# A change to a kernel

A Trainium2 kernel in raw Bass. Each change is traced through the code before it is run; then its result is given, and at the end why.

## The inputs

From the reference program:

~~~python
kernel_name = 'mk_xattn_seq_d1_seqx_r8_93e95c'
~~~

The reference program's inputs, by name, type and shape:

~~~text
x: float32 [16, 256, 128]
ctx_1024: float32 [16, 64, 128]
mask_BxSxS2_bk0: bool [16, 256, 64]
L0_xattn_qn_w: float32 [128]
L0_xattn_qn_b: float32 [128]
L0_xattn_cn_w: float32 [128]
L0_xattn_cn_b: float32 [128]
L0_xattn_n2_w: float32 [128]
L0_xattn_n2_b: float32 [128]
L0_xattn_q_w: float32 [128, 128]
L0_xattn_kv_w: float32 [128, 256]
L0_xattn_proj_w: float32 [128, 128]
L0_xattn_proj_b: float32 [128]
L0_xattn_fc1_w: float32 [128, 512]
L0_xattn_fc1_b: float32 [512]
L0_xattn_fc2_w: float32 [512, 128]
L0_xattn_fc2_b: float32 [128]
~~~

## The kernel

This version passes the check below.

~~~python
from contextlib import ExitStack
import numpy as np
import concourse.bass as bass
from concourse import mybir
F32 = mybir.dt.float32
F32R = mybir.dt.float32r
BF16 = mybir.dt.bfloat16
ALU = mybir.AluOpType
ACT = mybir.ActivationFunctionType
AX = mybir.AxisListType
P = 128
B, N, M, C = 16, 256, 64, 128
H = 16
D = C // H
HID = 4 * C
EPS = 1e-5
SCALE = float(D) ** -0.5
BIG = float(2.0 ** 96)
G = 4
HG = H // G
R = HG * D
TB = N // P
NT = B * TB
NC = B * M // P
XC = (0, 6, 16, NT)
NPAIR = H // 2
RX, RM = R, R + 2 * H
KH = HID // P
CH = 4
NCH = NT // CH
NA = NT - 2 * CH
WQ, WK, WV, WP, W1, W2 = 0, C, 2 * C, 3 * C, 4 * C, 4 * C + HID
WCOLS = W2 + HID
def ds(start, size):
    return bass.ds(start, size)
def xattn_block(nc, x, ctx_in, mask, mask_t, weights, vecs, rows, ident_in, identb_in, hsel_in, vsel_in,
                rsel_in, ident_m_in, out):
    stack = ExitStack()
    with stack:
        def sb(name, shape, dt):
            return stack.enter_context(nc.sbuf_tensor(name, shape, dt))
        def sem(name):
            return stack.enter_context(nc.semaphore(name))
        bank = [stack.enter_context(nc.psum_tensor(f"bank{n}", [P, 512], F32)) for n in range(8)]
        w = sb("w", [P, WCOLS], F32)
        vec = sb("vec", [P, 6 + KH], F32)
        row = sb("row", [P, 2, C], F32)
        ident = sb("ident", [P, P], F32)
        identb = sb("identb", [P, P], BF16)
        hsel = sb("hsel", [P, HG], F32)
        vsel = sb("vsel", [P, 2, R], F32)
        ident_m = sb("ident_m", [P, M], F32)
        rsel = sb("rsel", [P, NPAIR, P], F32R)
        xs = sb("xs", [P, NT, C], F32)
        x1 = sb("x1", [P, NT, C], F32)
        wq = sb("wq", [P, C], F32)
        wk = sb("wk", [P, C], F32)
        wv = sb("wv", [P, C], F32)
        w1 = sb("w1", [P, HID], F32)
        w1hl = sb("w1hl", [P, 2, HID], F32R)
        b1 = sb("b1", [P, KH], F32)
        pb = sb("pb", [P, C], F32)
        fold = sb("fold", [P, 2, P], F32)
        fcol = sb("fcol", [P, 3], F32)
        ones = sb("ones", [P, P], F32)
        cs = sb("cs", [P, NC, C], F32)
        cn = sb("cn", [P, NC, C], F32)
        ct = sb("ct", [P, B, 2, M], F32)
        khl = sb("khl", [P, 2, B * M], F32R)
        ks = sb("ks", [P, G, B * M], F32R)
        vraw = sb("vraw", [P, B, C], F32)
        mkw = sb("mkw", [P, NT, M // 4], mybir.dt.int32)
        mk = mkw[:, :, :].bitcast(mybir.dt.uint8)
        mktw = sb("mktw", [P, B // 2 * N // 4], mybir.dt.int32)
        mkt = mktw[:, :].bitcast(mybir.dt.uint8)
        maskt = sb("maskt", [P, B // 2, N], F32R)
        allm = sb("allm", [P, NT], F32)
        NS, N0 = NC + NT, NC + XC[1]
        stats = sb("stats", [P, NS, 6], F32)
        sa = sb("sa", [P, NS], F32)
        sd = sb("sd", [P, NS], F32)
        sq = sb("sq", [P, NS], F32)
        mean = sb("mean", [P, NS], F32)
        var = sb("var", [P, NS], F32)
        lnv = sb("lnv", [P, NS], F32)
        rseed = sb("rseed", [P, NS], F32)
        rstd = sb("rstd", [P, NS], F32)
        shift = sb("shift", [P, NS], F32)
        ln_done, nr_done, dr_done = sem("ln_done"), sem("nr_done"), sem("dr_done")
        stats2 = sb("stats2", [P, NT, 6], F32)
        xn = [sb(f"xn{p}", [P, TB, C], F32) for p in range(2)]
        xt = sb("xt", [P, N], F32)
        qhl = [sb(f"qhl{p}", [P, 2, N], F32R) for p in range(2)]
        qs = [sb(f"qs{p}", [P, G, N], F32R) for p in range(4)]
        kbd = [sb(f"kbd{p}", [P, G, HG, M], F32R) for p in range(2)]
        vbd = [sb(f"vbd{p}", [P, G, 2, R], F32) for p in range(2)]
        mc = [sb(f"mc{p}", [P, TB, P], BF16) for p in range(2)]
        qm = [sb(f"qm{p}", [P, G, N], F32R) for p in range(4)]
        km = [sb(f"km{p}", [P, G, HG, M], F32R) for p in range(2)]
        cmax = sb("cmax", [P, TB, H], F32)
        pt = [sb(f"pt{p}", [P, NPAIR, N], F32) for p in range(2)]
        lnd = sb("lnd", [P, N], F32)
        rden = sb("rden", [P, N], F32)
        nr = sb("nr", [P, N], F32)
        dr = sb("dr", [P, N], F32)
        on = [sb(f"on{p}", [P, N], F32) for p in range(2)]
        h2 = [sb(f"h2{p}", [P, CH, C], F32) for p in range(2)]
        hhl = [qs[p][:, :, :].rearrange("p (k a) n -> p k (a n)", k=2) for p in range(2)]
        gl = [pt[p][:, :, :].rearrange("p (k a) n -> p k (a n)", k=KH) for p in range(2)]
        x1b = [cs[:, CH * p:CH * p + CH, :] for p in range(2)]
        yo = [cn[:, CH * p:CH * p + CH, :] for p in range(2)]
        s_bank = bank[0:4]
        t_bank = bank[4:6]
        od = bank[6]
        misc = bank[7]
        ld_w, ld_f, ld_v, ld_c, ld_k, ld_t, ld_m = (
            sem("ld_w"), sem("ld_f"), sem("ld_v"), sem("ld_c"), sem("ld_k"), sem("ld_t"), sem("ld_m"))
        ld_x = [sem(f"ld_x{n}") for n in range(3)]
        dve = sem("dve_chain")
        wfold_in, qfold_mm, wready, bfold_mm, b1_done, bv_copied, pb_mm = (
            sem("wfold_in"), sem("qfold_mm"), sem("wready"), sem("bfold_mm"), sem("b1_done"),
            sem("bv_copied"), sem("pb_mm"))
        var_ready, lnv_done, seed_ready, scales_ready = (
            sem("var_ready"), sem("lnv_done"), sem("seed_ready"), sem("scales_ready"))
        cn_ready, ct_tr, ct_ready, ct_twice, k_mm, k_hi, k_split = (
            sem("cn_ready"), sem("ct_tr"), sem("ct_ready"), sem("ct_twice"), sem("k_mm"), sem("k_hi"), sem("k_split"))
        ks_loaded = [sem(f"ks_loaded{n}") for n in range(2)]
        v_mm, v_ready, mask_ready, pb_ready = sem("v_mm"), sem("v_ready"), sem("mask_ready"), sem("pb_ready")
        w1_done, w1_hi, w1_split = sem("w1_done"), sem("w1_hi"), sem("w1_split")
        xn_done, xt_tr, xt_done, q_mm, qhi_done, qlo_done = (
            sem("xn_done"), sem("xt_tr"), sem("xt_done"), sem("q_mm"), sem("qhi_done"), sem("qlo_done"))
        qs_loaded = [sem(f"qs_loaded{p}") for p in range(4)]
        qm_loaded = [sem(f"qm_loaded{p}") for p in range(4)]
        ld_i, ident_spread, zero_rows = sem("ld_i"), sem("ident_spread"), sem("zero_rows")
        zero_rsel, zero_km, ones_set = sem("zero_rsel"), sem("zero_km"), sem("ones_set")
        km_done, kbd_done, vbd_done, xb_done = sem("km_done"), sem("kbd_done"), sem("vbd_done"), sem("xb_done")
        s_mm, s_red, chi_done, clo_done, mct_tr, mct_done = (
            sem("s_mm"), sem("s_red"), sem("chi_done"), sem("clo_done"), sem("mct_tr"), sem("mct_done"))
        t_mm, exp_done, od_mm, rden_done, on_done, pj_mm, x1_done, st2_done = (
            sem("t_mm"), sem("exp_done"), sem("od_mm"), sem("rden_done"), sem("on_done"), sem("pj_mm"),
            sem("x1_done"), sem("st2_done"))
        h2_done, h2_tr, hhi_done, hlo_done, f1_mm, gelu_done, y_mm, y_done = (
            sem("h2_done"), sem("h2_tr"), sem("hhi_done"),
            sem("hlo_done"), sem("f1_mm"), sem("gelu_done"), sem("y_mm"), sem("y_done"))
        x1b_done = sem("x1b_done")
        yo_free = [sem("yo_free0"), sem("yo_free1")]
        block = stack.enter_context(nc.Block())
        def has(b):
            return not isinstance(b, int) or 0 <= b < B
        def hasc(j):
            return not isinstance(j, int) or 0 <= j < NCH
        def wait(eng, s, value):
            if not isinstance(value, int) or value > 0:
                eng.wait_ge(s, value)
        def value(eng, v):
            return v if isinstance(v, int) else eng.snap(v)
        def copy_mask(eng, b, turn):
            at, pair = M * (turn % 2), value(eng, (b - turn % 2) // 2)
            eng.dma_start(
                qm[turn][RM:P, :, :].bitcast(F32),
                maskt[at:at + M, ds(pair, 1), :].bitcast(F32).to_broadcast([M, G, N]))\
                .then_inc(qm_loaded[turn], 16)
        def steps(eng, step):
            for i in range(2):
                step(i, i)
            loops = (B - 5) // 4
            with eng.Fori(0, loops) as t:
                for e in range(2, 6):
                    step(4 * t + e, e % 4)
            for i in range(4 * loops + 2, B - 1):
                step(i, i % 4)
        def copied_slots(b, turn):
            return 16 * (b - turn) + 64
        def copied_for_max(b, turn):
            return 8 * (b - turn) + 32
        def chunk_steps(eng, step, first=0):
            for j in range(first, 2):
                step(j, j)
            with eng.Fori(0, 2) as t:
                step(2 * t + 2, 0)
                step(2 * t + 3, 1)
            for j in range(6, NCH + 1):
                step(j, j % 2)
        @block.sync
        def _(sp):
            for par in range(2):
                sp.sem_inc(yo_free[par], 16)
            xv = x.rearrange("b (t p) c -> p (b t) c", p=P)
            sp.dma_start(ident_m[RM:P, :], ident_m_in).then_inc(ld_i, 16)
            sp.dma_start(cs[:, :, :], ctx_in.rearrange("(u e) m c -> (e m) u c", e=2)).then_inc(ld_c, 16)
            sp.dma_start(xs[:, 0:XC[1], :], xv[:, 0:XC[1], :]).then_inc(ld_x[0], 16)
            sp.dma_start(vec[:, :], vecs).then_inc(ld_v, 16)
            sp.dma_start(ident[:, :], ident_in).then_inc(ld_v, 16)
            sp.dma_start(mkw[:, :, :], mask).then_inc(ld_k, 16)
            sp.dma_start(mktw[:, :], mask_t).then_inc(ld_t, 16)
            sp.dma_start(w[:, 0:W1], weights[:, 0:W1]).then_inc(ld_w, 16)
            sp.dma_start(xs[:, XC[1]:XC[2], :], xv[:, XC[1]:XC[2], :]).then_inc(ld_x[1], 16)
            sp.dma_start(w[:, W1:WCOLS], weights[:, W1:WCOLS]).then_inc(ld_f, 16)
            sp.dma_start(xs[:, XC[2]:XC[3], :], xv[:, XC[2]:XC[3], :]).then_inc(ld_x[2], 16)
            def key_slots(n):
                cols = slice(512 * n, 512 * n + 512)
                for part, done in enumerate((k_hi, k_split)):
                    sp.wait_ge(done, n + 1)
                    for s in (part, part + 2):
                        sp.dma_start(ks[R * s:R * s + R, :, cols].bitcast(F32), khl[:, part, cols].bitcast(F32))\
                          .then_inc(ks_loaded[n], 16)
            def slots(b, turn):
                for part, done in enumerate((qhi_done, qlo_done)):
                    sp.wait_ge(done, b + 1)
                    if part == 0:
                        sp.dma_start(qm[turn][0:R, :, :].bitcast(F32), qhl[turn % 2][:, 0, :].bitcast(F32))\
                          .then_inc(qm_loaded[turn], 16)
                    for s in range(2):
                        at = R * (2 * part + s)
                        sp.dma_start(qs[turn][at:at + R, :, :].bitcast(F32), qhl[turn % 2][:, part, :].bitcast(F32))\
                          .then_inc(qs_loaded[turn], 16)
            sp.wait_ge(zero_km, 2)
            def zero_place(turn):
                sp.dma_start(qm[turn][RX:RM, :, :].rearrange("p g n -> p (g n)").bitcast(F32),
                             km[0][RX:RM, :, :, :].rearrange("p g h m -> p (g h m)").bitcast(F32))\
                  .then_inc(zero_rows, 16)
            zero_place(0)
            zero_place(1)
            sp.wait_ge(mask_ready, 1)
            copy_mask(sp, 0, 0)
            copy_mask(sp, 1, 1)
            key_slots(0)
            slots(0, 0)
            slots(1, 1)
            for b in range(2, 4):
                zero_place(b)
                copy_mask(sp, b, b)
            key_slots(1)
            slots(2, 2)
            slots(3, 3)
            with sp.Fori(0, B // 4 - 1) as t:
                for e in range(4):
                    slots(4 * t + e + 4, e)
            ov = out.rearrange("b (t p) c -> p (b t) c", p=P)
            def store(j, par):
                first, ready = value(sp, CH * j), value(sp, j + 1)
                sp.wait_ge(y_done, ready)
                sp.dma_start(ov[:, ds(first, CH), :], yo[par][:, :, :]).then_inc(yo_free[par], 16)
            with sp.Fori(0, NCH // 2) as t:
                store(2 * t, 0)
                store(2 * t + 1, 1)
            for par in range(2):
                sp.wait_ge(yo_free[par], 16 * (NCH // 2) + 16)
        @block.gpsimd
        def _(pool):
            pool.dma_start(identb[:, :].bitcast(mybir.dt.uint16), identb_in).then_inc(ld_m, 16)
            pool.dma_start(row[:, :, :], rows.partition_broadcast(P)).then_inc(ld_m, 16)
            pool.dma_start(hsel[:, :], hsel_in).then_inc(ld_m, 16)
            pool.dma_start(vsel[:, :, :], vsel_in).then_inc(ld_m, 16)
            pool.dma_start(rsel[RX:RM, :, :], rsel_in.bitcast(F32R)).then_inc(ld_m, 16)
            pool.wait_ge(ld_f, 16)
            pool.wait_ge(ld_v, 32)
            nc.gpsimd.tensor_tensor(w1[:, :], w[:, W1:W1 + HID], vec[:, 4:5].to_broadcast([P, HID]), ALU.mult)\
                .then_inc(w1_done, 1)
            pool.wait_ge(ld_m, 80)
            def project_bias(b):
                nc.gpsimd.tensor_tensor(
                    x1[:, ds(TB * b, TB), :], xs[:, ds(TB * b, TB), :],
                    pb[:, :].unsqueeze(1).to_broadcast([P, TB, C]), ALU.add).then_inc(xb_done, 1)
            def k_for_max(b, par):
                nc.gpsimd.tensor_tensor(
                    km[par][0:R, :, :, :],
                    ks[0:R, :, ds(M * b, M)].bitcast(F32).unsqueeze(2).to_broadcast([R, G, HG, M]),
                    hsel[0:R, :].unsqueeze(1).unsqueeze(3).to_broadcast([R, G, HG, M]), ALU.mult)\
                    .then_inc(km_done, 1)
            def k_slots(b, par):
                nc.gpsimd.tensor_tensor(
                    kbd[par][:, :, :, :],
                    ks[:, :, ds(M * b, M)].bitcast(F32).unsqueeze(2).to_broadcast([P, G, HG, M]),
                    hsel[:, :].unsqueeze(1).unsqueeze(3).to_broadcast([P, G, HG, M]), ALU.mult)\
                    .then_inc(kbd_done, 1)
            def prepare(b, par):
                pool.wait_ge(t_mm, 4 * (b - 1))
                if not isinstance(b, int) or b + 1 < B:
                    k_for_max(b + 1, 1 - par)
                k_slots(b, par)
            def prepare_v(b, par):
                wait(pool, od_mm, b - 1)
                nc.gpsimd.tensor_tensor(
                    vbd[par][:, :, :, :],
                    vraw[:, ds(b, 1), :].rearrange("p o (q r) -> p (o q) r", q=G).unsqueeze(2)
                    .to_broadcast([P, G, 2, R]),
                    vsel[:, :, :].unsqueeze(1).to_broadcast([P, G, 2, R]), ALU.mult).then_inc(vbd_done, 1)
            pool.wait_ge(ks_loaded[0], 64)
            k_for_max(0, 0)
            k_for_max(1, 1)
            k_slots(0, 0)
            pool.wait_ge(s_mm, 4)
            k_for_max(2, 0)
            k_slots(1, 1)
            pool.wait_ge(w1_hi, 1)
            nc.gpsimd.tensor_tensor(w1hl[:, 1, :], w1[:, :], w1hl[:, 0, :].bitcast(F32), ALU.subtract)\
                .then_inc(w1_split, 1)
            pool.wait_ge(v_ready, 4)
            prepare_v(0, 0)
            pool.wait_ge(pb_ready, 1)
            for n in range(3):
                pool.wait_ge(ld_x[n], 16)
            project_bias(0)
            prepare(2, 0)
            prepare_v(1, 1)
            project_bias(1)
            pool.wait_ge(ks_loaded[1], 64)
            with pool.Fori(0, (B - 4) // 2) as t:
                prepare(2 * t + 3, 1)
                prepare_v(2 * t + 2, 0)
                project_bias(2 * t + 2)
                prepare(2 * t + 4, 0)
                prepare_v(2 * t + 3, 1)
                project_bias(2 * t + 3)
            prepare(B - 1, 1)
            prepare_v(B - 2, 0)
            project_bias(B - 2)
            prepare_v(B - 1, 1)
            project_bias(B - 1)
            def residual(j, par):
                pool.wait_ge(x1_done, B)
                wait(pool, y_done, j - 1)
                nc.gpsimd.tensor_tensor(
                    x1b[par][:, :, :], x1[:, ds(CH * j, CH), :],
                    row[:, 1:2, :].to_broadcast([P, CH, C]), ALU.add).then_inc(x1b_done, 1)
            residual(0, 0)
            residual(1, 1)
            with pool.Fori(0, NCH // 2 - 1) as t:
                residual(2 * t + 2, 0)
                residual(2 * t + 3, 1)
        @block.scalar
        def _(act):
            nc.scalar.preload_act_table_set("natural_log_exp_and_others")
            act.wait_ge(ld_i, 16)
            for every in (km[0][RM:P, :, :, :].rearrange("p g h m -> p (g h) m"),
                          km[1][RM:P, :, :, :].rearrange("p g h m -> p (g h) m"),
                          rsel[RM:P, :, :].rearrange("p j (e m) -> p (j e) m", m=M)):
                last = nc.scalar.activation(every, ident_m[RM:P, :].unsqueeze(1).to_broadcast([M, H, M]), ACT.Copy)
            last.then_inc(ident_spread, 1)
            def seeds(turn, at, n):
                act.wait_ge(var_ready, turn + 1)
                nc.scalar.activation(lnv[:, at:at + n], var[:, at:at + n], ACT.Ln).then_inc(lnv_done, 1)
                act.wait_ge(lnv_done, turn + 1)
                nc.scalar.activation(rseed[:, at:at + n], lnv[:, at:at + n], ACT.Exp, scale=-0.5)\
                    .then_inc(seed_ready, 1)
            def context_copied(n, e, done):
                nc.scalar.activation(ct[:, 8 * n:8 * n + 8, e, :],
                                     t_bank[n][:, :].rearrange("p (b m) -> p b m", m=M), ACT.Copy).then_inc(done, 1)
            def k_high(n):
                act.wait_ge(k_mm, n + 1)
                nc.scalar.activation(khl[:, 0, 512 * n:512 * n + 512], s_bank[n][:, :], ACT.Identity,
                                     bias=fcol[:, 1:2]).then_inc(k_hi, 1)
            def normalise(b, par):
                wait(act, xt_tr, b - 1)
                for t in range(TB):
                    last = nc.scalar.activation(
                        xn[par][:, t, :], xs[:, ds(TB * b + t, 1), :].squeeze(1), ACT.Identity,
                        bias=shift[:, ds(NC + TB * b + t, 1)], scale=rstd[:, ds(NC + TB * b + t, 1)])
                last.then_inc(xn_done, 1)
            def x_copied(b):
                act.wait_ge(xt_tr, b + 1)
                nc.scalar.activation(xt[:, :], misc[:, 0:N], ACT.Copy).then_inc(xt_done, 1)
            def q_high(b, turn):
                act.wait_ge(q_mm, b + 1)
                if not isinstance(b, int) or b >= 2:
                    before = (turn + 2) % 4
                    act.wait_ge(qs_loaded[before], copied_slots(b - 2, before))
                nc.scalar.activation(qhl[turn % 2][:, 0, :], misc[:, 0:N], ACT.Copy).then_inc(qhi_done, 1)
            def inverse(b, nd=od):
                act.wait_ge(od_mm, b + 1)
                if isinstance(b, int) and b >= B - 2:
                    act.wait_ge(on_done, b)
                nc.scalar.activation(lnd[:, :], nd[:, N:2 * N], ACT.Ln).then_inc(ln_done, 1)
                act.wait_ge(ln_done, b + 1)
                nc.scalar.activation(rden[:, :], lnd[:, :], ACT.Exp, scale=-1.0).then_inc(rden_done, 1)
            def mct_copied(b, turn):
                act.wait_ge(mct_tr, b + 1)
                nc.scalar.activation(qm[turn][RX:RM, 0, :], misc[RX:RM, 0:N // 2].bitcast(BF16), ACT.Copy)\
                    .then_inc(mct_done, 1)
            def mask_copied(b, turn):
                copy_mask(act, b, turn)
            seeds(0, 0, NC)
            act.wait_ge(ld_t, 16)
            nc.scalar.activation(maskt[:, :, :], mkt.rearrange("p (b n) -> p b n", n=N), ACT.Copy, scale=-BIG)\
                .then_inc(mask_ready, 1)
            act.wait_ge(ct_tr, 1)
            context_copied(0, 0, ct_ready)
            seeds(1, NC, XC[1])
            act.wait_ge(ct_tr, 2)
            context_copied(1, 0, ct_ready)
            act.wait_ge(scales_ready, 1)
            normalise(0, 0)
            act.wait_ge(wready, 3)
            k_high(0)
            x_copied(0)
            q_high(0, 0)
            normalise(1, 1)
            k_high(1)
            x_copied(1)
            q_high(1, 1)
            for n in range(2):
                context_copied(n, 1, ct_twice)
            normalise(2, 0)
            act.wait_ge(w1_done, 1)
            nc.scalar.activation(w1hl[:, 0, :], w1[:, :], ACT.Copy).then_inc(w1_hi, 1)
            def v_copied(n):
                act.wait_ge(v_mm, n + 1)
                nc.scalar.activation(vraw[:, 4 * n:4 * n + 4, :],
                                     t_bank[n % 2][:, :].rearrange("p (b c) -> p b c", c=C),
                                     ACT.Copy).then_inc(v_ready, 1)
            v_copied(0)
            x_copied(2)
            v_copied(1)
            q_high(2, 2)
            mct_copied(0, 0)
            v_copied(2)
            seeds(2, N0, NS - N0)
            v_copied(3)
            act.wait_ge(scales_ready, 2)
            def exps(b, k, par):
                if k == 0:
                    wait(act, od_mm, b - 1)
                act.wait_ge(t_mm, 4 * b + k + 1)
                nc.scalar.activation(pt[par][:, 2 * k:2 * k + 2, :],
                                     t_bank[k % 2][:, :].rearrange("p (j n) -> p j n", j=2),
                                     ACT.Exp, scale=SCALE).then_inc(exp_done, 1)
            def step(i, turn):
                par = turn % 2
                if has(i + 3):
                    normalise(i + 3, 1 - par)
                if has(i - 2):
                    inverse(i - 2)
                for k in range(4):
                    if has(i):
                        exps(i, k, par)
                    if k == 0 and has(i + 1):
                        mct_copied(i + 1, (turn + 1) % 4)
                    if k == 1 and has(i + 3):
                        x_copied(i + 3)
                    if k == 3 and has(i + 3):
                        q_high(i + 3, (turn + 3) % 4)
                    if k == 3 and has(i + 4):
                        mask_copied(i + 4, turn)
                    if k == 1 and isinstance(i, int) and i == B - 2:
                        seeds(3, 0, NA)
            steps(act, step)
            def h_high(j, par):
                act.wait_ge(h2_tr, j + 1)
                wait(act, f1_mm, KH * (j - 1))
                nc.scalar.activation(hhl[par][:, 0, :], misc[:, :], ACT.Copy).then_inc(hhi_done, 1)
            inverse(B - 3)
            exps(B - 1, 0, 1)
            exps(B - 1, 1, 1)
            h_high(0, 0)
            exps(B - 1, 2, 1)
            exps(B - 1, 3, 1)
            inverse(B - 2, s_bank[3])
            inverse(B - 1)
            nc.scalar.preload_act_table_set("gelu_and_others")
            def mlp(j, par):
                for k in range(KH):
                    if hasc(j):
                        if k == 0:
                            wait(act, y_mm, j - 1)
                        act.wait_ge(f1_mm, KH * j + k + 1)
                        nc.scalar.activation(gl[par][:, k, :], s_bank[k][:, :], ACT.Gelu, bias=b1[:, k:k + 1])\
                            .then_inc(gelu_done, 1)
                    if k == 1 and hasc(j + 1):
                        h_high(j + 1, 1 - par)
                if isinstance(j, int) and j == 1:
                    nc.scalar.preload_act_table_set("natural_log_exp_and_others")
                    seeds(4, NA, NT - NA)
                    nc.scalar.preload_act_table_set("gelu_and_others")
            chunk_steps(act, mlp)
        @block.vector
        def _(v):
            chain = [0]
            def link(ins):
                chain[0] += 1
                ins.then_inc(dve, 1)
                v.wait_ge(dve, chain[0])
            def variance(st, at, n):
                c = slice(at, at + n)
                nc.vector.tensor_tensor(sa[:, c], st[:, c, 2], st[:, c, 5], ALU.add)
                nc.vector.tensor_tensor(mean[:, c], st[:, c, 1], st[:, c, 4], ALU.add)
                link(nc.vector.tensor_tensor(sd[:, c], st[:, c, 1], st[:, c, 4], ALU.subtract))
                nc.vector.tensor_scalar(mean[:, c], mean[:, c], 0.5, None, ALU.mult)
                nc.vector.tensor_scalar(sa[:, c], sa[:, c], 1.0 / C, EPS, ALU.mult, ALU.add)
                link(nc.vector.scalar_tensor_tensor(sq[:, c], sd[:, c], 0.25, sd[:, c], ALU.mult, ALU.mult))
                nc.vector.tensor_tensor(var[:, c], sq[:, c], sa[:, c], ALU.add).then_inc(var_ready, 1)
            def inverse_std(turn, at, n):
                c = slice(at, at + n)
                v.wait_ge(seed_ready, turn + 1)
                link(nc.vector.scalar_tensor_tensor(sa[:, c], var[:, c], -0.5, rseed[:, c], ALU.mult, ALU.mult))
                link(nc.vector.tensor_tensor(sq[:, c], sa[:, c], rseed[:, c], ALU.mult))
                link(nc.vector.scalar_tensor_tensor(rstd[:, c], sq[:, c], 1.5, rseed[:, c], ALU.add, ALU.mult))
            def all_masked(t0, t1):
                link(nc.vector.tensor_reduce(allm[:, t0:t1], mk[:, t0:t1, :], AX.X, ALU.min))
                link(nc.vector.tensor_scalar(allm[:, t0:t1], allm[:, t0:t1], -1.0, 1.0, ALU.mult, ALU.add))
            def x_scales(t0, t1):
                c = slice(NC + t0, NC + t1)
                link(nc.vector.tensor_tensor(rstd[:, c], rstd[:, c], allm[:, t0:t1], ALU.mult))
                link(nc.vector.tensor_tensor(shift[:, c], mean[:, c], rstd[:, c], ALU.mult))
                nc.vector.tensor_tensor(shift[:, c], allm[:, t0:t1], shift[:, c], ALU.subtract)\
                    .then_inc(scales_ready, 1)
            def x_stats(t0, t1):
                for t in range(t0, t1):
                    last = nc.vector.bn_stats(stats[:, NC + t, :], xs[:, t, :])
                return last
            nc.vector.memset(ones[:, :], 1.0).then_inc(ones_set, 1)
            v.wait_ge(ones_set, 1)
            for par in range(2):
                nc.vector.tensor_scalar(km[par][RX:RM, :, :, :].rearrange("p g h m -> p (g h m)"),
                                        ones[RX:RM, 0:1].to_broadcast([2 * H, G * HG * M]), 0.0, None, ALU.mult)\
                    .then_inc(zero_km, 1)
            nc.vector.tensor_scalar(rsel[0:R, :, :], ones[0:R, :].unsqueeze(1).to_broadcast([R, NPAIR, P]), 0.0,
                                    None, ALU.mult).then_inc(zero_rsel, 1)
            for par in range(2):
                nc.vector.memset(mc[par][:, :, :], 0.0)
            v.wait_ge(ld_c, 16)
            for u in range(NC):
                last = nc.vector.bn_stats(stats[:, u, :], cs[:, u, :])
            link(last)
            variance(stats, 0, NC)
            v.wait_ge(ld_v, 32)
            link(nc.vector.tensor_tensor(fcol[:, 0:1], vec[:, 1:2], vec[:, 0:1], ALU.subtract))
            nc.vector.tensor_scalar(fold[:, 0, :], ones[:, :], fcol[:, 0:1], 1.0 / C, ALU.mult, ALU.mult)\
                .then_inc(wfold_in, 1)
            inverse_std(0, 0, NC)
            def context_normalised(n):
                for u in range(4 * n, 4 * n + 4):
                    last = nc.vector.tensor_scalar(cn[:, u, :], cs[:, u, :], mean[:, u:u + 1], rstd[:, u:u + 1],
                                                   ALU.subtract, ALU.mult)
                last.then_inc(cn_ready, 1)
            context_normalised(0)
            v.wait_ge(ld_w, 16)
            nc.vector.tensor_scalar(wk[:, :], w[:, WK:WK + C], vec[:, 2:3], None, ALU.mult).then_inc(wready, 1)
            v.wait_ge(ld_x[0], 16)
            link(x_stats(0, XC[1]))
            v.wait_ge(qfold_mm, 1)
            nc.vector.scalar_tensor_tensor(wq[:, :], w[:, WQ:WQ + C], vec[:, 0:1], od[:, 128:128 + C],
                                           ALU.mult, ALU.add).then_inc(wready, 1)
            nc.vector.tensor_copy(fcol[:, 1:2], od[:, 0:1]).then_inc(wready, 1)
            variance(stats, NC, XC[1])
            context_normalised(1)
            v.wait_ge(ld_k, 16)
            all_masked(0, XC[1])
            inverse_std(1, NC, XC[1])
            x_scales(0, XC[1])
            nc.vector.tensor_scalar(wv[:, :], w[:, WV:WV + C], vec[:, 2:3], None, ALU.mult).then_inc(wready, 1)
            nc.vector.tensor_scalar(fold[:, 1, :], ones[:, :], od[:, 1:2], None, ALU.mult).then_inc(bv_copied, 1)
            def k_low(n):
                v.wait_ge(k_hi, n + 1)
                nc.vector.scalar_tensor_tensor(
                    khl[:, 1, 512 * n:512 * n + 512], s_bank[n][:, :], fcol[:, 1:2],
                    khl[:, 0, 512 * n:512 * n + 512].bitcast(F32), ALU.add, ALU.subtract).then_inc(k_split, 1)
            def q_low(b, par):
                v.wait_ge(qhi_done, b + 1)
                nc.vector.tensor_tensor(qhl[par][:, 1, :], misc[:, 0:N], qhl[par][:, 0, :].bitcast(F32),
                                        ALU.subtract).then_inc(qlo_done, 1)
            def maxima(b, k):
                t, half = k // 2, k % 2
                v.wait_ge(s_mm, 4 * b + k + 1)
                nc.vector.tensor_reduce(cmax[:, t, 8 * half:8 * half + 8],
                                        s_bank[k][:, :].rearrange("p (h m) -> p h m", m=M), AX.X, ALU.max)\
                    .then_inc(s_red, 1)
            def max_parts(b, par):
                v.wait_ge(s_red, 4 * b + 4)
                wait(v, mct_tr, b - 1)
                nc.vector.tensor_scalar(mc[par][:, :, RX:RX + H], cmax[:, :, :], -1.0, None, ALU.mult)\
                    .then_inc(chi_done, 1)
                v.wait_ge(chi_done, b + 1)
                nc.vector.scalar_tensor_tensor(mc[par][:, :, RX + H:RM], cmax[:, :, :], -1.0,
                                               mc[par][:, :, RX:RX + H], ALU.mult, ALU.subtract)\
                    .then_inc(clo_done, 1)
            def add_residual(b, pj=misc):
                v.wait_ge(pj_mm, b + 1)
                v.wait_ge(xb_done, b + 1)
                nc.vector.tensor_tensor(x1[:, ds(TB * b, TB), :], x1[:, ds(TB * b, TB), :],
                                        pj[:, 0:N].rearrange("p (t c) -> p t c", t=TB),
                                        ALU.subtract).then_inc(x1_done, 1)
            def quotient(b, par, nd=od):
                v.wait_ge(rden_done, b + 1)
                nc.vector.tensor_tensor(nr[:, :], nd[:, 0:N], rden[:, :], ALU.mult).then_inc(nr_done, 1)
                nc.vector.tensor_tensor(dr[:, :], nd[:, N:2 * N], rden[:, :], ALU.mult).then_inc(dr_done, 1)
                v.wait_ge(nr_done, b + 1)
                v.wait_ge(dr_done, b + 1)
                nc.vector.scalar_tensor_tensor(on[par][:, :], dr[:, :], 2.0, nr[:, :], ALU.subtract, ALU.mult)\
                    .then_inc(on_done, 1)
            def row_stats(b):
                v.wait_ge(x1_done, b + 1)
                for t in range(TB):
                    last = nc.vector.bn_stats(stats2[:, ds(TB * b + t, 1), :].squeeze(1),
                                              x1[:, ds(TB * b + t, 1), :].squeeze(1))
                last.then_inc(st2_done, 1)
            v.wait_ge(ld_x[1], 16)
            x_stats(XC[1], 9)
            k_low(0)
            x_stats(9, 11)
            q_low(0, 0)
            all_masked(XC[1], NT)
            k_low(1)
            v.wait_ge(ld_m, 80)
            v.wait_ge(pb_mm, 1)
            nc.vector.tensor_tensor(pb[:, :], od[:, 0:C], row[:, 0, :], ALU.add).then_inc(pb_ready, 1)
            q_low(1, 1)
            x_stats(11, XC[2])
            v.wait_ge(ld_x[2], 16)
            link(x_stats(XC[2], NT))
            for k in range(4):
                maxima(0, k)
            max_parts(0, 0)
            variance(stats, N0, NS - N0)
            q_low(2, 0)
            for k in range(4):
                maxima(1, k)
            max_parts(1, 1)
            inverse_std(2, N0, NS - N0)
            x_scales(XC[1], NT)
            v.wait_ge(bfold_mm, 1)
            nc.vector.tensor_tensor(b1[:, :], od[:, 256:256 + KH], vec[:, 6:6 + KH], ALU.add).then_inc(b1_done, 1)
            def step(i, turn):
                par = turn % 2
                if isinstance(i, int) and i == B - 2:
                    v.wait_ge(st2_done, B - 4)
                    variance(stats2, 0, NA)
                if has(i - 2):
                    quotient(i - 2, par)
                for k in range(4):
                    if has(i + 2):
                        maxima(i + 2, k)
                    if k == 2 and has(i + 3):
                        q_low(i + 3, 1 - par)
                if has(i - 2):
                    add_residual(i - 2)
                if has(i + 2):
                    max_parts(i + 2, par)
                if has(i - 2):
                    row_stats(i - 2)
            steps(v, step)
            def normalise(j, par):
                wait(v, h2_tr, j - 1)
                for t in range(CH):
                    last = nc.vector.tensor_scalar(
                        h2[par][:, t, :], x1[:, ds(CH * j + t, 1), :].squeeze(1), mean[:, ds(CH * j + t, 1)],
                        rstd[:, ds(CH * j + t, 1)], ALU.subtract, ALU.mult)
                last.then_inc(h2_done, 1)
            def h_low(j, par):
                v.wait_ge(hhi_done, j + 1)
                nc.vector.tensor_tensor(hhl[par][:, 1, :], misc[:, :], hhl[par][:, 0, :].bitcast(F32),
                                        ALU.subtract).then_inc(hlo_done, 1)
            def result(j, par):
                v.wait_ge(y_mm, j + 1)
                v.wait_ge(x1b_done, j + 1)
                v.wait_ge(yo_free[par], 16 * (j // 2 + 1) if isinstance(j, int) else 8 * (j - par) + 16)
                nc.vector.tensor_tensor(yo[par][:, :, :], t_bank[par][:, :].rearrange("p (t c) -> p t c", t=CH),
                                        x1b[par][:, :, :], ALU.add).then_inc(y_done, 1)
            inverse_std(3, 0, NA)
            normalise(0, 0)
            quotient(B - 3, 1)
            h_low(0, 0)
            normalise(1, 1)
            add_residual(B - 3, s_bank[2])
            row_stats(B - 3)
            quotient(B - 2, 0, s_bank[3])
            quotient(B - 1, 1)
            add_residual(B - 2, t_bank[0])
            def mlp(j, par):
                if hasc(j + 1):
                    h_low(j + 1, 1 - par)
                if isinstance(j, int) and j == 0:
                    add_residual(B - 1, t_bank[1])
                    row_stats(B - 2)
                    row_stats(B - 1)
                    v.wait_ge(st2_done, B)
                    variance(stats2, NA, NT - NA)
                if hasc(j + 2):
                    normalise(j + 2, par)
                if hasc(j - 1):
                    result(j - 1, 1 - par)
                if isinstance(j, int) and j == 1:
                    inverse_std(4, NA, NT - NA)
            chunk_steps(v, mlp)
        @block.tensor
        def _(pe):
            def mm(o, lhsT, rhs, start, stop, **kw):
                return nc.tensor.matmul(o, lhsT, rhs, start=start, stop=stop, **kw)
            pe.wait_ge(ld_v, 32)
            pe.wait_ge(ld_w, 16)
            mm(od[:, 0:1], w[:, WK:WK + C], vec[:, 3:4], True, True)
            mm(od[:, 1:2], w[:, WV:WV + C], vec[:, 3:4], True, True)
            pe.wait_ge(wfold_in, 1)
            mm(od[:, 128:128 + C], fold[:, 0, :], w[:, WQ:WQ + C], True, True).then_inc(qfold_mm, 1)
            def context_transposed(n):
                pe.wait_ge(cn_ready, n + 1)
                for u in range(4):
                    last = nc.tensor.transpose(t_bank[n][:, P * u:P * u + P], cn[:, 4 * n + u, :], ident[:, :])
                last.then_inc(ct_tr, 1)
            def keys(n):
                pe.wait_ge(ct_ready, n + 1)
                mm(s_bank[n][:, :], wk[:, :], ct[:, 8 * n:8 * n + 8, 0, :], True, True).then_inc(k_mm, 1)
            def values(n):
                pe.wait_ge(ct_twice, 2)
                pe.wait_ge(wready, 4)
                wait(pe, v_ready, n - 1)
                for e in range(4):
                    last = mm(t_bank[n % 2][:, C * e:C * e + C], ct[:, 4 * n + e, :, :], wv[:, :], True, True)
                last.then_inc(v_mm, 1)
            def x_transposed(b, par):
                pe.wait_ge(xn_done, b + 1)
                for t in range(TB):
                    last = nc.tensor.transpose(misc[:, P * t:P * t + P], xn[par][:, t, :], ident[:, :])
                last.then_inc(xt_tr, 1)
            def project_q(b):
                pe.wait_ge(xt_done, b + 1)
                mm(misc[:, 0:N], wq[:, :], xt[:, :], True, True).then_inc(q_mm, 1)
            def scores_for_max(b, k, turn):
                t, half, par = k // 2, k % 2, turn % 2
                if k == 0:
                    pe.wait_ge(km_done, b + 1)
                    pe.wait_ge(qm_loaded[turn], copied_for_max(b, turn))
                wait(pe, s_red, 4 * (b - 1) + k + 1)
                for e in range(2):
                    g = 2 * half + e
                    last = mm(s_bank[k][:, 256 * e:256 * e + 256], qm[turn][:, g, P * t:P * t + P],
                              km[par][:, g, :, :], True, True)
                last.then_inc(s_mm, 1)
            def max_transposed(b, par):
                pe.wait_ge(clo_done, b + 1)
                for t in range(TB):
                    last = nc.tensor.transpose(misc[:, 64 * t:64 * t + 64].bitcast(BF16), mc[par][:, t, :],
                                               identb[:, :])
                last.then_inc(mct_tr, 1)
            def scores(b, k, turn):
                par = turn % 2
                if k == 0:
                    pe.wait_ge(kbd_done, b + 1)
                    pe.wait_ge(qs_loaded[turn], copied_slots(b, turn))
                    pe.wait_ge(mct_done, b + 1)
                wait(pe, exp_done, 4 * b + k - 1)
                for a in range(2):
                    o = t_bank[k % 2][:, N * a:N * a + N]
                    mm(o, kbd[par][:, k, 2 * a:2 * a + 2, :], qs[turn][:, k, :], True, False)
                    last = mm(o, rsel[:, 2 * k + a, :], qm[turn][:, 0, :], False, True)
                last.then_inc(t_mm, 1)
            def weighted(nd, par, lhs, off, a):
                for q in range(G):
                    last = mm(nd[R * q:R * q + R, off:off + N], lhs(q, a), pt[par][:, 2 * q + a, :],
                              a == 0, a == 1, tile_position=(0, R * q))
                return last
            def numerator(b, par, nd=od, read=None):
                pe.wait_ge(exp_done, 4 * b + 4)
                pe.wait_ge(vbd_done, b + 1)
                wait(pe, on_done, b if read is None else read)
                if isinstance(b, int) and b == 0:
                    pe.wait_ge(b1_done, 1)
                for a in range(2):
                    weighted(nd, par, lambda q, a: vbd[par][:, q, a, :], 0, a)
            def denominator(b, par, a, nd=od):
                last = weighted(nd, par, lambda q, a: vsel[:, a, :], N, a)
                if a == 1:
                    last.then_inc(od_mm, 1)
            def project(b, par, pj=misc):
                pe.wait_ge(on_done, b + 1)
                for t in range(TB):
                    last = mm(pj[:, P * t:P * t + P], on[par][:, P * t:P * t + P], w[:, WP:WP + C], True, True)
                last.then_inc(pj_mm, 1)
            context_transposed(0)
            pe.wait_ge(wready, 1)
            keys(0)
            context_transposed(1)
            x_transposed(0, 0)
            pe.wait_ge(wready, 2)
            project_q(0)
            keys(1)
            pe.wait_ge(bv_copied, 1)
            mm(od[:, 0:C], fold[:, 1, :], w[:, WP:WP + C], True, True).then_inc(pb_mm, 1)
            pe.wait_ge(qlo_done, 1)
            x_transposed(1, 1)
            project_q(1)
            pe.wait_ge(k_split, 2)
            pe.wait_ge(ident_spread, 1)
            pe.wait_ge(zero_km, 2)
            pe.wait_ge(zero_rows, 64)
            pe.wait_ge(zero_rsel, 1)
            for k in range(4):
                scores_for_max(0, k, 0)
            values(0)
            pe.wait_ge(qlo_done, 2)
            x_transposed(2, 0)
            values(1)
            project_q(2)
            for k in range(4):
                scores_for_max(1, k, 1)
            pe.wait_ge(qlo_done, 3)
            max_transposed(0, 0)
            values(2)
            pe.wait_ge(ld_f, 16)
            for k in range(KH):
                last = mm(od[:, 256 + k:257 + k], w[:, W1 + P * k:W1 + P * k + P], vec[:, 5:6], True, True)
            last.then_inc(bfold_mm, 1)
            values(3)
            pe.wait_ge(v_ready, 4)
            def step(i, turn):
                par, ahead = turn % 2, (turn + 2) % 4
                for k in range(2):
                    if has(i):
                        scores(i, k, turn)
                if has(i + 1):
                    max_transposed(i + 1, 1 - par)
                for k in range(2):
                    if has(i + 2):
                        scores_for_max(i + 2, k, ahead)
                if has(i):
                    scores(i, 2, turn)
                if has(i + 3):
                    pe.wait_ge(mct_done, i + 2)
                    x_transposed(i + 3, 1 - par)
                if has(i + 2):
                    scores_for_max(i + 2, 2, ahead)
                if has(i):
                    scores(i, 3, turn)
                if has(i + 3):
                    project_q(i + 3)
                if has(i + 2):
                    scores_for_max(i + 2, 3, ahead)
                if has(i - 1):
                    numerator(i - 1, 1 - par)
                    denominator(i - 1, 1 - par, 0)
                if has(i + 3):
                    pe.wait_ge(qlo_done, i + 4)
                if has(i - 2):
                    if isinstance(i, int):
                        pe.wait_ge(mct_done, min(i + 2, B))
                    project(i - 2, par)
                if has(i - 1):
                    denominator(i - 1, 1 - par, 1)
                if has(i - 2) and not has(i + 2):
                    pe.wait_ge(x1_done, i - 1)
            steps(pe, step)
            def h_transposed(j, par):
                pe.wait_ge(h2_done, j + 1)
                wait(pe, hlo_done, j)
                for t in range(CH):
                    last = nc.tensor.transpose(misc[:, P * t:P * t + P], h2[par][:, t, :], ident[:, :])
                last.then_inc(h2_tr, 1)
            def fc1(j, k, par):
                if isinstance(j, int) and j == 0:
                    if k == 0:
                        pe.wait_ge(w1_split, 1)
                    if k == 2:
                        pe.wait_ge(x1_done, B - 2)
                    if k == 3:
                        pe.wait_ge(on_done, B - 1)
                if k == 0:
                    pe.wait_ge(hlo_done, j + 1)
                wait(pe, gelu_done, KH * (j - 1) + k + 1)
                o = s_bank[k][:, :]
                mm(o, w1hl[:, 0, P * k:P * k + P], hhl[par][:, 0, :], True, False)
                mm(o, w1hl[:, 0, P * k:P * k + P], hhl[par][:, 1, :], False, False)
                mm(o, w1hl[:, 1, P * k:P * k + P], hhl[par][:, 0, :], False, True).then_inc(f1_mm, 1)
            def fc2(j, par):
                pe.wait_ge(gelu_done, KH * j + KH)
                if isinstance(j, int) and j == 0:
                    pe.wait_ge(x1_done, B)
                wait(pe, y_done, j)
                for t in range(CH):
                    for k in range(KH):
                        last = mm(t_bank[par][:, C * t:C * t + C], gl[par][:, k, P * t:P * t + P],
                                  w[:, W2 + C * k:W2 + C * k + C], k == 0, k == KH - 1)
                last.then_inc(y_mm, 1)
            def mlp(j, par):
                for k in range(KH):
                    if hasc(j):
                        fc1(j, k, par)
                    if k == 1 and hasc(j + 1):
                        h_transposed(j + 1, 1 - par)
                if hasc(j - 1):
                    fc2(j - 1, 1 - par)
            scores(B - 1, 0, 3)
            scores(B - 1, 1, 3)
            numerator(B - 2, 0, s_bank[3], 0)
            h_transposed(0, 0)
            scores(B - 1, 2, 3)
            scores(B - 1, 3, 3)
            denominator(B - 2, 0, 0, s_bank[3])
            denominator(B - 2, 0, 1, s_bank[3])
            project(B - 3, 1, s_bank[2])
            numerator(B - 1, 1, od, B - 2)
            denominator(B - 1, 1, 0)
            denominator(B - 1, 1, 1)
            fc1(0, 0, 0)
            project(B - 2, 0, t_bank[0])
            fc1(0, 1, 0)
            fc1(0, 2, 0)
            fc1(0, 3, 0)
            h_transposed(1, 1)
            project(B - 1, 1, t_bank[1])
            chunk_steps(pe, mlp, 1)
def bf16_bits(ones):
    return np.where(ones == 1, 0x3F80, 0).astype(np.uint16)
def constants():
    ident = np.eye(P, dtype=np.float32)
    hsel = np.zeros((P, HG), np.float32)
    for p in range(P):
        hsel[p, (p % R) // D] = 1
    vsel = np.zeros((P, 2, R), np.float32)
    for p in range(P):
        for a in range(2):
            h = 2 * a + p // M
            vsel[p, a, D * h:D * h + D] = 1
    rsel = np.zeros((2 * H, NPAIR, P), np.float32)
    for j in range(NPAIR):
        for e in range(2):
            for part in range(2):
                rsel[H * part + 2 * j + e, j, M * e:M * e + M] = 1
    return ident, bf16_bits(ident), hsel, vsel, rsel, np.eye(M, dtype=np.float32)
def by_slot_row(w):
    return w.reshape(C, G, R).transpose(0, 2, 1).reshape(C, C)
def kernel(**inputs):
    import concourse.bacc as bacc
    from concourse.bass_utils import run_bass_kernel_spmd
    a = {k.replace("L0_xattn_", ""): np.asarray(v) for k, v in inputs.items()}
    mask = np.ascontiguousarray(a["mask_BxSxS2_bk0"].reshape(NT, P, M).transpose(1, 0, 2)).view(np.int32)
    mask_t = np.ascontiguousarray(a["mask_BxSxS2_bk0"].reshape(B // 2, 2, N, M).transpose(1, 3, 0, 2)
                                  .reshape(P, B // 2 * N)).view(np.int32)
    fc2 = a["fc2_w"].reshape(KH, P, C).transpose(1, 0, 2).reshape(P, HID)
    weights = np.concatenate([by_slot_row(a["q_w"]), by_slot_row(a["kv_w"][:, :C]), a["kv_w"][:, C:], a["proj_w"],
                              a["fc1_w"], fc2], axis=1)
    vecs = np.stack([a["qn_w"], a["qn_b"], a["cn_w"], a["cn_b"], a["n2_w"], a["n2_b"],
                     *a["fc1_b"].reshape(KH, P)], axis=1)
    rows = np.stack([a["proj_b"], a["fc2_b"]])
    ident, identb, hsel, vsel, rsel, ident_m = constants()
    arrays = {"x": a["x"], "ctx": a["ctx_1024"], "mask": mask, "mask_t": mask_t, "weights": weights, "vecs": vecs, "rows": rows,
              "ident": ident, "identb": identb, "hsel": hsel, "vsel": vsel, "rsel": rsel,
              "ident_m": ident_m}
    arrays = {k: np.ascontiguousarray(v) for k, v in arrays.items()}
    nc = bacc.Bacc("TRN2", target_bir_lowering=False, num_devices=1)
    aps = [nc.dram_tensor(f"in_{k}", v.shape, mybir.dt.from_np(v.dtype), kind="ExternalInput").ap()
           for k, v in arrays.items()]
    out = nc.dram_tensor("out", (B, N, C), F32, kind="ExternalOutput").ap()
    xattn_block(nc, *aps, out)
    r = run_bass_kernel_spmd(nc, [{f"in_{k}": v for k, v in arrays.items()}], core_ids=[0])
    return r.results[0]["out"]
~~~

## The check

Each version is built for the chip and then run in the instruction-level simulator with its race detector on. The run must end, and the outputs must be finite and agree with the reference within bounds. A version can fail by a data race, a semaphore race, a deadlock, NaN or inf, wrong values, a read of memory that it has not written, or a refusal by the build. The simulator fills memory that was never written with NaN and refuses most reads of bytes that still belong to an earlier tile. The race detector takes semaphore waits and drains, with what follows from them, as order. Queue order serves between TensorE's matmuls and transposes, except in the row-tile case below; on another engine it does not order a compute instruction's write after an earlier compute instruction's read, whatever the distance. It also counts as data races, when nothing orders them, two engines on one PSUM bank and 32-partition quadrant, reads included; two matmuls from different row tiles of one tiling mode into one bank and quadrant; and two Pool instructions in which different Q7 cores both read or both write the same 16 partitions, the cores being counted from each operand's start partition. A wait on an engine's compute instruction covers its earlier compute instructions. Most reads of SBUF or PSUM bytes last written under another tensor's name are refused, padding included.

## Change 1, to the kernel above

~~~diff
--- before.py
+++ after.py
@@ -131,7 +131,7 @@
             sem("xn_done"), sem("xt_tr"), sem("xt_done"), sem("q_mm"), sem("qhi_done"), sem("qlo_done"))
         qs_loaded = [sem(f"qs_loaded{p}") for p in range(4)]
         qm_loaded = [sem(f"qm_loaded{p}") for p in range(4)]
-        ld_i, ident_spread, zero_rows = sem("ld_i"), sem("ident_spread"), sem("zero_rows")
+        ld_i, ident_spread = sem("ld_i"), sem("ident_spread")
         zero_rsel, zero_km, ones_set = sem("zero_rsel"), sem("zero_km"), sem("ones_set")
         km_done, kbd_done, vbd_done, xb_done = sem("km_done"), sem("kbd_done"), sem("vbd_done"), sem("xb_done")
         s_mm, s_red, chi_done, clo_done, mct_tr, mct_done = (
@@ -172,7 +172,7 @@
         def copied_slots(b, turn):
             return 16 * (b - turn) + 64
         def copied_for_max(b, turn):
-            return 8 * (b - turn) + 32
+            return 8 * (b - turn) + 48
         def chunk_steps(eng, step, first=0):
             for j in range(first, 2):
                 step(j, j)
@@ -218,7 +218,7 @@
             def zero_place(turn):
                 sp.dma_start(qm[turn][RX:RM, :, :].rearrange("p g n -> p (g n)").bitcast(F32),
                              km[0][RX:RM, :, :, :].rearrange("p g h m -> p (g h m)").bitcast(F32))\
-                  .then_inc(zero_rows, 16)
+                  .then_inc(qm_loaded[turn], 16)
             zero_place(0)
             zero_place(1)
             sp.wait_ge(mask_ready, 1)
@@ -387,12 +387,12 @@
             act.wait_ge(ct_tr, 1)
             context_copied(0, 0, ct_ready)
             seeds(1, NC, XC[1])
+            act.wait_ge(wready, 3)
+            k_high(0)
             act.wait_ge(ct_tr, 2)
             context_copied(1, 0, ct_ready)
             act.wait_ge(scales_ready, 1)
             normalise(0, 0)
-            act.wait_ge(wready, 3)
-            k_high(0)
             x_copied(0)
             q_high(0, 0)
             normalise(1, 1)
@@ -782,7 +782,6 @@
             pe.wait_ge(k_split, 2)
             pe.wait_ge(ident_spread, 1)
             pe.wait_ge(zero_km, 2)
-            pe.wait_ge(zero_rows, 64)
             pe.wait_ge(zero_rsel, 1)
             for k in range(4):
                 scores_for_max(0, k, 0)
~~~

### Trace

1. The hunks, in order.
   - The `zero_rows` semaphore is dropped.
   - `copied_for_max` rises from base 32 to 48; it is a threshold on `qm_loaded[turn]`.
   - `zero_place` now increments `qm_loaded[turn]`; it copies `km[0]` rows 32:64 into `qm[turn]` rows 32:64.
   - On ACT, `wait_ge(wready, 3)` and `k_high(0)` (reads `s_bank[0]` and `fcol`, writes `khl`) move ahead of `context_copied(1, 0, ct_ready)`, the `scales_ready` wait and `normalise(0, 0)`.
   - PE loses `wait_ge(zero_rows, 64)`.

2. Names. `zero_rows` had three places: the declaration, `.then_inc` and one PE wait. All three are gone, so the build meets no undefined name.

3. Counts on `qm_loaded`. For turn 0 they are `zero_place(0)` 16, `copy_mask(sp,0,0)` 16, and the part 0 copy in `slots(0,0)` 16, which total 48. PE waits for 8*(0-0)+48 = 48. Turns 2 and 3 take 16 each from the `range(2, 4)` loop's zero and mask copies, plus 16 from `slots`: 48 again. For b=4, turn 0, `mask_copied(4,0)` and `slots(4,0)` add 32, giving 80 = 8*4+48. For b=8 it is 112 = 8*8+48. For the last batch, b=15, turn 3: 48+3*32 = 144 = 8*12+48. Each threshold equals the full total.

4. Could a later increment fill a wait in place of an outstanding one? The Trainium skill's DMA page warns that two DMAs in flight sharing a semaphore may do this when an intermediate total is awaited. The next increments on turn 0 are `mask_copied(4, 0)`, issued after `exps(0,3)` waits for `t_mm` 4, and `slots(4, 0)`, behind `qhi_done` 5. PE reaches `scores(0, ...)` only after its own `qm_loaded[0]` wait for b=0, and `project_q(4)` is in PE step 1, later still. Nothing beyond 48 can arrive before that wait. The same chain separates 80 from 112.

5. Is the zero write ordered with `mct_copied`, which writes `qm[turn][RX:RM, 0, :]`? `mct_copied(b)` waits `mct_tr` b+1; `max_transposed(b)` waits `clo_done` b+1; that follows `s_red`, hence all `s_mm` of b, hence the `qm_loaded` wait that includes `zero_place(turn)`. This holds separately for turns 0, 1, 2 and 3. PE reads of the zero rows sit behind the same wait.

6. Does `zero_place` lose protection for its source? It reads `km[0]` rows 32:64 after `zero_km` 2. Pool writes `km` rows 0:32 and ACT rows 64:128, so nobody rewrites the source rows.

7. What else did the removed PE wait bring? It implied SP had passed `qlo_done` 2. PE's next `misc` write, `x_transposed(2, 0)`, has its own `wait_ge(qlo_done, 2)`. `s_bank[0]` and `s_bank[1]` are released by `k_split` 2, `rsel` by `ident_spread` and `zero_rsel`; its `ld_m` rows arrive through DVE's wait before `clo_done`. `q_high(2)` overwrites `qhl[0]`, which a DMA into `qm[0]` reads; `project_q(2)` follows `scores_for_max(0, 0, 0)`, so the 48 wait covers that read. In a middle trip `project_q(i+3)` comes after the wait for i+2, and the wait for i+1 lies before that.

8. The ACT move: could it close a cycle? `seeds(1, ...)` waits `var_ready` 2, which DVE issues after `wready` 3, so the `wready` wait is already met. `k_mm` 1 comes from `keys(0)`, which needs `ct_ready` 1 from `context_copied(0)`, earlier on ACT, and `wready` 1. In PE order it precedes `context_transposed(1)`. ACT therefore does not wait on anything behind itself. DVE's `inverse_std(1)` needs `seed_ready` 2, supplied before `k_high(0)`.

9. Who relied on `k_hi` 1 covering `context_copied(1)` or `normalise(0)`? DVE `k_low(0)` needs only `khl`, `s_bank[0]` and `fcol`. SP key slots read `khl`. PE takes `ct_ready` 2 for `keys(1)` and `xn_done` 1 for `x_transposed(0)`. DVE's next writes to `var`, `rstd` and `shift` use other columns than those ACT reads in `seeds(1, ...)` and `normalise(0)`. `s_bank[0]` passes PE to ACT by `k_mm`, ACT to DVE by `k_hi`, and to PE by `k_split`. The bank stays separated.

10. Weighing: no fault was found in counts, order, banks or progress. The riskiest new access is `zero_place(2)` or `zero_place(3)` against `mct_copied` on the same rows; the exact 48 in `pe.wait_ge(qm_loaded[turn], copied_for_max(b, turn))` closes it. The forecast is a pass.

Verdict before the run: it passes the check (chance of passing: 95 in 100).

### Result

The version passed the check.

## Why change 1 passed

A near version failed with a semaphore race:

~~~text
SemaphoreRace: SP (I-91) increments semaphore 157:zero_rows from 32 to 48 and is not ordered after PE (I-1960)'s wait for it >= 32, which can be met by SP (I-66) (incremented it to 16), SP (I-67) (incremented it to 32) and also by SP (I-67) (incremented it to 32) and this update: on hardware the wait may pass after either.
~~~

From that version to this one:

~~~diff
--- before.py
+++ after.py
@@ -132,5 +132,5 @@
         qs_loaded = [sem(f"qs_loaded{p}") for p in range(4)]
         qm_loaded = [sem(f"qm_loaded{p}") for p in range(4)]
-        ld_i, ident_spread, zero_rows = sem("ld_i"), sem("ident_spread"), sem("zero_rows")
+        ld_i, ident_spread = sem("ld_i"), sem("ident_spread")
         zero_rsel, zero_km, ones_set = sem("zero_rsel"), sem("zero_km"), sem("ones_set")
         km_done, kbd_done, vbd_done, xb_done = sem("km_done"), sem("kbd_done"), sem("vbd_done"), sem("xb_done")
@@ -173,5 +173,5 @@
             return 16 * (b - turn) + 64
         def copied_for_max(b, turn):
-            return 8 * (b - turn) + 32
+            return 8 * (b - turn) + 48
         def chunk_steps(eng, step, first=0):
             for j in range(first, 2):
@@ -219,5 +219,5 @@
                 sp.dma_start(qm[turn][RX:RM, :, :].rearrange("p g n -> p (g n)").bitcast(F32),
                              km[0][RX:RM, :, :, :].rearrange("p g h m -> p (g h m)").bitcast(F32))\
-                  .then_inc(zero_rows, 16)
+                  .then_inc(qm_loaded[turn], 16)
             zero_place(0)
             zero_place(1)
@@ -783,5 +783,4 @@
             pe.wait_ge(ident_spread, 1)
             pe.wait_ge(zero_km, 2)
-            pe.wait_ge(zero_rows, 32)
             pe.wait_ge(zero_rsel, 1)
             for k in range(4):
@@ -803,5 +802,4 @@
             values(3)
             pe.wait_ge(v_ready, 4)
-            pe.wait_ge(zero_rows, 64)
             def step(i, turn):
                 par, ahead = turn % 2, (turn + 2) % 4
~~~

The place most easily broken is the count of zero copies. `zero_place(0)` and `zero_place(1)` are issued early, while turns 2 and 3 follow `slots(1, 1)`. In the near version all four raise one `zero_rows`, and PE awaits 32 of the 64. SP goes on to `zero_place(2)` with nothing that holds it behind that wait or behind the two completions that the wait counts. The message names this: SP (I-91) raises `zero_rows` from 32 to 48 and is not ordered after PE (I-1960)'s wait for 32. The rule comes from the message. The DMA page of the Trainium skill gives the reason: completions of DMAs in flight on one semaphore can fill a wait for a smaller total.

Here `.then_inc(qm_loaded[turn], 16)` puts each copy on its own turn's semaphore. Zero rows, mask and high part give 3 × 16 = 48, which is all of the first fill, and `8 * (b - turn) + 48` awaits exactly that. The next increments on turn 0 come from `mask_copied(4, 0)`, behind `t_mm` 4, and `slots(4, 0)`, behind `project_q(4)`; both follow PE's wait for 48. Later fills add 32 each, so 80, 112 and 144 are full totals too. The same wait orders the zero writes before `mct_copied`, through `s_mm`, `s_red`, `clo_done` and `mct_tr`.

The moved `k_high(0)` needs only `wready` 3 and `k_mm` 1, neither of which depends on the ACT work now behind it.

The trace in hindsight. The forecast was right. Steps 3 and 4 decided it: they recount 48, 80, 112 and 144 as full totals and show that no turn 0 increment beyond 48 can precede PE's wait. Step 5 closes the zero rows against `mct_copied`, step 7 what the removed wait had implied, and steps 8 and 9 the ACT reordering. The result settles for the simulator the doubt about sharing `qm_loaded` among three DMAs; a run on the chip is not run.

To carry over. When DMA increments move onto another semaphore, add up every increment up to each wait, check that the wait asks for the full total, and check that the next increment on that semaphore is ordered after it or after the increments that it counts.
